# A change to a kernel

A Trainium2 kernel in raw Bass. Each change is traced through the code before it is run; then its result is given, and at the end why.

## The inputs

From the reference program:

~~~python
kernel_name = 'mk_seq_postln_d2_jaxref_r8_5b15f9'
~~~

The reference program's inputs, by name, type and shape:

~~~text
L0_attn_x: float32 [1, 1024, 512]
L0_attn_w_attn: float32 [1536, 512]
L0_attn_w_proj: float32 [512, 512]
L0_attn_adapter_wte: float32 [10, 512]
L0_attn_gating: float32 [1]
L0_ffn_Wq: float32 [64, 512]
L0_ffn_Wr: float32 [48, 64]
L0_ffn_aux_keys: float32 [128, 64]
L0_ffn_aux_values: float32 [128, 512]
L0_ffn_Wvd: float32 [32, 512]
L0_ffn_Wvu: float32 [512, 32]
L0_ffn_Wu1: float32 [128, 512]
L0_ffn_bu1: float32 [128]
L0_ffn_Wu2: float32 [1, 128]
L0_ffn_bu2: float32 [1]
L0_ffn_gate_w1: float32 []
L0_ffn_gate_bias: float32 []
L0_ffn_log_rel: float32 [128]
L1_attn_Wq: float32 [512, 512]
L1_attn_Wk: float32 [512, 128]
L1_attn_Wv: float32 [512, 128]
L1_attn_Wo: float32 [512, 512]
L1_ffn_gate_w: float32 [1376, 512]
L1_ffn_up_w: float32 [1376, 512]
L1_ffn_down_w: float32 [512, 1376]
L1_ffn_gate_scale: float32 []
L1_ffn_up_scale: float32 []
L1_ffn_down_scale: float32 []
~~~

## The kernel

This version passes the check below. Parts that the changes do not touch are left out, as marked.

~~~python
from contextlib import ExitStack
from itertools import accumulate
import numpy as np
import concourse.bass as bass
from concourse import mybir
F32 = mybir.dt.float32
BF16 = mybir.dt.bfloat16
F32R = mybir.dt.float32r
ALU = mybir.AluOpType
ACT = mybir.ActivationFunctionType
AX = mybir.AxisListType.X
P = 128
T, C = 1024, 512
H, D = 32, 16
NT = T // P
KC = C // P
CH = T // 512
R = 4
NG = H // R
KV1 = 8
NPART = 3
# ... lines 22 to 25 left out
ADP = 10
HPT = P // D
AW = HPT * ADP
BOT, RDIM, NSLOT, VB, HU = 64, 48, 128, 32, 128
# ... lines 30 to 34 left out
NPB = 4
NS, NK = 6, 3
M_X, M_XT, M_V, M_O, M_S = 0, 16384, 32768, 49152, 81920
M_P, M_VG, M_W, M_F, M_SMALL, M_ID = 131072, 147456, 155648, 180224, 196608, 207040
# ... lines 39 to 41 left out
def view(arena, offset, dims, dtype=F32, parts=P):
    n = int(np.prod(dims))
    size = 4 if dtype == F32 else 2
    assert offset % 4 == 0 and (n * size) % 4 == 0
    ap = arena[0:parts, offset // 4:offset // 4 + n * size // 4]
    if dtype != F32:
        ap = ap.bitcast(dtype)
    if len(dims) > 1:
        names = "abcd"[:len(dims)]
        ap = ap.rearrange(f"p ({' '.join(names)}) -> p {' '.join(names)}",
                          **{k: int(v) for k, v in zip(names, dims)})
    return ap
class Chain:
    def __init__(self, engine, semaphore):
        self.engine, self.semaphore, self.count = engine, semaphore, 0
    def __call__(self, instruction):
        self.later(instruction)
        self.all()
    def later(self, instruction):
        self.count += 1
        instruction.then_inc(self.semaphore, 1)
    def all(self):
        self.engine.wait_ge(self.semaphore, self.count)
def build(nc, d, out):
    with ExitStack() as stack:
        base = -(-nc.sbuf_base // 32) * 32
        stack.enter_context(nc.sbuf_tensor("fence", [P, MAP_END // 4], F32))
        def at(name, offset, shape, dtype=F32):
            return nc.alloc_sbuf_tensor_at(name, shape, dtype, offset=base + offset)
        x_tok = at("x_tok", M_X, [P, NT, C])
        xT = at("xT", M_XT, [P, KC, T])
        v_tok = at("v_tok", M_V, [P, NT, C])
        arena_o = at("arena_o", M_O, [P, 8192])
# ... lines 75 to 78 left out
        arena_w = at("arena_w", M_W, [P, 6144])
        arena_f = at("arena_f", M_F, [P, 4096])
        small = at("small", M_SMALL, [P, 2600])
        ident = at("ident", M_ID, [P, P])
# ... lines 83 to 85 left out
        wv0_hl = [at(f"wv0_{n}", M_S + 24576 * n + 16384, [P, KC, C], F32R) for n in range(2)]
        x0_hl = [at("x0_h", M_XT, [P, KC, T], F32R), at("x0_l", M_X, [P, KC, T], F32R)]
# ... lines 88 to 90 left out
        wo_hl = [[at(f"wo{n}_h", M_W + 16384, [P, KC, C], F32R),
# ... lines 92 to 94 left out
        psum = stack.enter_context(nc.psum_tensor("psum", [P, 8, 512], F32))
        q_parts = [nc.dram_tensor(f"q_parts{n}", [H, NPART, D, T], BF16, kind="Internal").ap()
                   for n in range(2)]
        k_parts = [nc.dram_tensor(f"k_parts{n}", [NPART, D, h, T], BF16, kind="Internal").ap()
# ... lines 99 to 104 left out
        wvu_b = view(small, 4288, [C], parts=VB)
# ... lines 106 to 110 left out
        bu2, gate_w1, gate_bias, gating, s_gate, s_up, s_down = (scal[:, n:n + 1] for n in range(7))
        ones = view(small, 8932, [P])
        eps = view(small, 9444, [1])
        ad = dict(
            a_rep=view(arena_f, 8192, [KC, AW]),
            ak_bd=view(arena_f, 9472, [KC, AW]),
# ... lines 117 to 123 stand in the diff
        load_and_project(nc, d, 0, dict(
            ad=ad, stacked=stacked,
            x_tok=x_tok, v_tok=v_tok, arena_o=arena_o, arena_p=arena_p, arena_w=arena_w,
            arena_f=arena_f, ident=ident, ident_b=ident_b, maskb=maskb, psum=psum, v_grp=v_grp,
            w_hl=w0_hl, wv_hl=wv0_hl, x_hl=x0_hl, q_parts=q_parts[0], k_parts=k_parts[0], ones=ones, eps=eps,
            small_loads=[
                (wq_b, d["f_wqT"]), (wr_b, d["f_wrT"]), (akey_b, d["f_akeyT"]), (av_b, d["f_avT"]),
                (wvd_b, d["f_wvdT"]), (wvu_b, d["f_wvuT"]), (wu1_b, d["f_wu1T"]),
                (wu2_b, d["f_wu2T"]), (bu1_b, d["f_bu1"]), (logrel_b, d["f_logrel"]),
                *[(scal[:, n:n + 1], d[k]) for n, k in enumerate(
                    ["f_bu2", "f_gate_w1", "f_gate_bias", "gating", "s_gate", "s_up", "s_down"])],
# ... lines 135 to 142 stand in the diff
        finish_attention(nc, 0, d, x_loaded, x_tok, xT, ad["y"], arena_o, arena_s, w1_raw, wo[1],
                         wo_hl[0], yT_hl, ident, eps, psum, None, None)
        lookup(nc, x_tok, xT, arena_o, arena_s, arena_p, w1_raw, w1_hl, x1_hl, ident, ones, eps, psum,
               wq_b, wr_b, akey_b, av_b, wvd_b, wvu_b, wu1_b, wu2_b, bu1_b, logrel_b,
               bu2, gate_w1, gate_bias, wo[1], wo_hl[1])
        att = Phase(nc, "att1", recycle=True)
        stacked = StackedOperands(att, 1, arena_s, q_parts[1], k_parts[1])
        load_and_project(nc, d, 1, dict(
            stacked=stacked,
            x_tok=x_tok, v_tok=v_tok, arena_o=arena_o, arena_p=arena_p, arena_w=arena_w,
            arena_f=arena_f, ident=ident, ident_b=ident_b, maskb=maskb, psum=psum, v_grp=v_grp,
            w_hl=w1_hl, x_hl=x1_hl, q_parts=q_parts[1], k_parts=k_parts[1], ones=ones, eps=eps,
            small_loads=[]))
# ... lines 156 to 160 left out
class Phase:
    def __init__(self, nc, name, recycle=False):
        self.nc, self.name, self.stack, self.sems = nc, name, ExitStack(), []
        self.recycle = recycle
    def __enter__(self):
        return self
    def sem(self, name):
        self.sems.append(self.nc.alloc_semaphore(f"{self.name}_{name}"))
        return self.sems[-1]
    def block(self):
        return self.stack.enter_context(self.nc.Block())
    def __exit__(self, *what):
        self.stack.__exit__(*what)
        if self.recycle and what[0] is None:
            self.nc.clear_and_free_semaphores(self.sems)
            self.nc.all_engine_barrier()
def products(pe, out, lhs, rhs, before=None):
    for k in range(KC):
        if before:
            before(k)
        for n, (i, j) in enumerate(((0, 0), (0, 1), (1, 0))):
            last = pe.matmul(out, lhs[i](k), rhs[j](k), start=k + n == 0, stop=k == KC - 1 and n == 2)
    return last
def load_and_project(nc, d, layer, m):
# ... lines 185 to 191 left out
    q_rot = view(m["arena_o"], 0, [KC, T])
    raw = view(m["arena_o"], 16384, [2, 512])
# ... lines 194 to 196 left out
    psum, v_tok, (wh, wl), (xh, xl) = m["psum"], m["v_tok"], m["w_hl"], m["x_hl"]
# ... lines 198 to 209 left out
    units = units + keys if layer == 0 else keys + sorted(units, key=lambda u: u[1])
    pieces = []
    if layer == 0:
        pieces += [(kind, k, 0) for k in range(KC) for kind in "xw"]
        for kind, n0 in (("x", 512), ("w", C), ("w", 2 * C)):
            pieces += [(kind, k, n0) for k in range(KC)]
    batches = [(n, n + 2) for n in range(0, 2 * KC, 2)] \
        + [(n, n + KC) for n in range(2 * KC, len(pieces), KC)]
    def batch_of(n):
        return next(b for b, (first, end) in enumerate(batches) if first <= n < end)
    def cut_of(piece):
        kind, k, n0 = piece
        if kind == "w" and n0 == 2 * C:
# ... lines 223 to 236 stand in the diff
        return q_rot[:, t, 512 * c:512 * c + 512] if kind == "q" else k_rot[:, n % 2, :]
    with Phase(nc, f"proj{layer}") as ph:
        aux_loaded, tables = ph.sem("aux_loaded"), [ph.sem(f"tables{c}") for c in range(CH)]
        rot_loaded = ph.sem("rot_loaded")
        proj_ready, raw_ready, rot_ready = ph.sem("proj_ready"), ph.sem("raw_ready"), ph.sem("rot_ready")
        cos_ready, sin_ready, sum_ready = ph.sem("cos_ready"), ph.sem("sin_ready"), ph.sem("sum_ready")
        hi_ready, res_ready, mid_ready = ph.sem("hi_ready"), ph.sem("res_ready"), ph.sem("mid_ready")
        lo_ready = ph.sem("lo_ready")
        stored = [ph.sem(f"stored{s}") for s in range(NPB)]
# ... lines 246 to 251 stand in the diff
        @block.sync
        def _(sp):
            def load_tables(c):
                cs = slice(512 * c, 512 * c + 512)
                sp.dma_start(cos[:, cs], d[f"cos{layer}"][:, cs]).then_inc(tables[c], 16)
                sp.dma_start(sin[:, cs], d[f"sin{layer}"][:, cs]).then_inc(tables[c], 16)
            for n, (kind, k, n0) in enumerate(pieces):
# ... lines 259 to 262 left out
                sp.dma_start(cut_of(pieces[n])[0], src[P * k:P * k + P, n0:n0 + 512])\
# ... lines 264 to 268 left out
            if layer == 0:
                sp.dma_start(ad["a_rep"], d["a_repT"].rearrange("(k p) n -> p k n", p=P))\
                    .then_inc(ad_loaded, 16)
                sp.dma_start(ad["hm_k"], d["hm_k"]).then_inc(ad_loaded, 16)
                sp.dma_start(ad["hm_v"], d["hm_v"]).then_inc(ad_loaded, 16)
                n_aux = 0
                for dst, src in ((m["ident"][:, :], d["ident"]),
# ... lines 276 to 279 left out
                    sp.dma_start(dst, src).then_inc(aux_loaded, 16)
                    n_aux += 1
            for n, (kind, t, c) in enumerate(units):
                sp.wait_ge(lo_ready, n + 1)
                for j in range(NPART):
                    hs, cs = slice(HPT * t, HPT * t + HPT), slice(512 * c, 512 * c + 512)
                    sp.dma_start(m["q_parts"][hs, j, :, cs] if kind == "q" else
                                 m["k_parts"][j, :, hs, cs].rearrange("d h t -> h d t"),
                                 part(n, j)).then_inc(stored[n % NPB], 16)
                if layer == 1 and n == 6:
                    for s in range(NPB):
                        sp.wait_ge(stored[s], 16 * NPART)
                    m["stacked"].load_first(sp)
# ... lines 293 to 298 stand in the diff
            def rotate(n):
                pe.wait_ge(raw_ready, n + 1)
                if n == 0:
                    pe.wait_ge(rot_loaded, 16)
                if n >= 2:
# ... lines 304 to 318 stand in the diff
                    pe.wait_ge(cut_l, KC * ((2 if c == 0 else 3) if kind == "q" else 4))
                col = (0 if kind == "q" else C) + P * t
                products(pe, psum[:, n % 2, :],
                         [lambda k, a=a: a[:, k, col:col + P] for a in (wh, wl)],
                         [lambda k, a=a: a[:, k, 512 * c:512 * c + 512] for a in (xh, xl)],
                         (lambda k: pe.wait_ge(cut_l, 2 * k + 2)) if layer == 0 and n == 0 else None)\
# ... lines 325 to 345 stand in the diff
                         [lambda k, a=a: a[:, k, C + nk * P:n_out] for a in (wh, wl)],
                         [lambda k, a=a: a[:, k, 512 * c:512 * c + 512] for a in (xh, xl)])\
                    .then_inc(v_ready, 1)
            for c in range(CH):
                pe.wait_ge(v_copied, c + 1)
                for t in range(4):
                    last = pe.transpose(psum[:, 6 + c, P * t:P * t + P],
                                        v_T[:, c, P * t:P * t + P], m["ident"][:, :])
                last.then_inc(v_ready, 1)
        @block.scalar
        def _(act):
            def high(n):
                act.wait_ge(sum_ready, n + 1)
                if n >= NPB:
                    act.wait_ge(stored[n % NPB], 16 * NPART * (n // NPB))
                act.copy(part(n, 0), rotated(n)).then_inc(hi_ready, 1)
            def mid(n):
                act.wait_ge(res_ready, n + 1)
                act.copy(part(n, 1), t_cos[:, n % 2, :]).then_inc(mid_ready, 1)
            def cut_high(n):
                first, end = batches[batch_of(n)]
                act.wait_ge(arrived[batch_of(n)], 16 * (end - first))
                raw_piece, h, _ = cut_of(pieces[n])
# ... lines 369 to 377 stand in the diff
                if n >= 2:
                    mid(n - 2)
                act.wait_ge(proj_ready, n + 1)
                if n >= 2:
                    act.wait_ge(rot_ready, n - 1)
                    act.wait_ge(cos_ready, n - 1)
# ... lines 384 to 396 stand in the diff
            for c in range(CH if layer == 1 else 0):
                act.wait_ge(v_ready, CH + c + 1)
                act.copy(v_tok[:, 4 * c:4 * c + 4, 0:P],
                         psum[:, 6 + c, :].rearrange("p (t f) -> p t f", f=P)).then_inc(v_copied, 1)
        @block.vector
        def _(dve):
            def low(n):
# ... lines 404 to 409 stand in the diff
                dve.tensor_tensor(lo, raw_piece, h.bitcast(F32), ALU.subtract).then_inc(cut_l, 1)
            for n in range(min(len(pieces), 2 * KC)):
                cut_low(n)
            for n, (kind, t, c) in enumerate(units):
# ... lines 414 to 422 left out
                dve.tensor_tensor(t_cos[:, n % 2, :], raw[:, n % 2, :],
                                  cos[:, 512 * c:512 * c + 512], ALU.mult).then_inc(cos_ready, 1)
                dve.wait_ge(rot_ready, n + 1)
                if n >= 2:
# ... lines 427 to 449 stand in the diff
                pool.memset(m["v_grp"][:, :, :, :, D:VW], 1.0).then_inc(consts, 1)
                pool.memset(m["ones"], 1.0).then_inc(consts, 1)
                pool.memset(m["eps"], EPS).then_inc(consts, 1)
                pool.memset(m["maskb"][:, :], 0.0).then_inc(consts, 1)
                pool.memset(m["ident_b"][:, :], 0.0).then_inc(consts, 1)
                pool.wait_ge(consts, 5)
                pool.affine_select(out=m["maskb"][:, :], in_=m["maskb"][:, :], compare_op=ALU.is_ge,
                                   fill=-BIG, base=0, pattern=[[-1, P]], channel_multiplier=1)\
                    .then_inc(consts, 1)
                pool.affine_select(out=m["ident_b"][:, :], in_=m["ident_b"][:, :],
                                   compare_op=ALU.not_equal, fill=1.0, base=0, pattern=[[-1, P]],
                                   channel_multiplier=1).then_inc(consts, 1)
                pool.wait_ge(consts, 7)
            for n, (kind, t, c) in enumerate(units):
                s = n % 2
                pool.wait_ge(cos_ready, n + 1)
                pool.wait_ge(sin_ready, n + 1)
                if kind == "k" and n >= 2:
                    pool.wait_ge(hi_ready, n - 1)
                pool.tensor_tensor(rotated(n), t_cos[:, s, :], t_sin[:, s, :], ALU.add)\
                    .then_inc(sum_ready, 1)
                pool.wait_ge(sum_ready, n + 1)
# ... lines 472 to 556 stand in the diff
            .then_inc(cut, 1)
class StackedOperands:
    def __init__(self, ph, layer, arena_s, q_parts, k_parts):
# ... lines 560 to 566 left out
    def wait_stored(self, engine):
        for sem, value in self.stored:
            engine.wait_ge(sem, value)
# ... lines 570 to 576 left out
    def load_k(self, sp, g, c, copies=range(6)):
        cs = slice(512 * c, 512 * c + 512)
        dst = self.k[:, g % NK, :].rearrange("p (h t) -> p h t", t=T)
        for kp, rows in enumerate(((0, 1, 2), (3, 4), (5,))):
            heads = self.k_parts[kp, :, self.kr * g:self.kr * g + self.kr, cs]
# ... lines 582 to 589 left out
            for j in rows:
                if j in copies:
                    sp.dma_start(dst[D * j:D * j + D, :, cs], heads).then_inc(self.k_loaded[g % NK][c], 16)
    def load_first(self, sp):
        self.load_q(sp, 0)
        self.load_k(sp, 0, 0)
        self.load_q(sp, 1)
        self.load_k(sp, 0, 1)
def attention(nc, layer, phase, stacked, arena_o, arena_p, arena_x, v_tok, v_grp, ident_b, maskb,
              psum, x_load=None, ad=None, ident=None):
    q_st, k_st, q_loaded, k_loaded, kr = stacked.q, stacked.k, stacked.q_loaded, stacked.k_loaded, stacked.kr
    scale = float(D) ** -0.5
# ... lines 602 to 612 left out
    def pieces(u):
        c = steps[u][0]
        out = []
        for i in range(4):
            for kc in range(c):
                out += [(i, (r,), kc, 512) for r in range(R)]
            heads = [(0, 1), (2, 3)] if i < 2 else [(r,) for r in range(R)]
# ... lines 620 to 638 left out
    blocks = [(u, kt) for u, (c, _) in enumerate(steps) for kt in range(n_tiles[c])]
    def first_column(c, kt):
        return max(0, P * kt - 512 * c)
    with phase as ph, ExitStack() as own:
        mx = own.enter_context(nc.sbuf_tensor(f"mx{layer}", [P, 2, CH, R * 4], F32))
        md = own.enter_context(nc.sbuf_tensor(f"md{layer}", [P, R * 4], F32))
        mst = own.enter_context(nc.sbuf_tensor(f"mst{layer}", [P, 2, NPART, R * 4], BF16))
        mT = own.enter_context(nc.sbuf_tensor(f"mT{layer}", [NPART * R * 4, 2, P], BF16))
        max_loaded = [ph.sem(f"max_loaded{s}") for s in range(NS)]
        qk_ready, qk_taken = ph.sem("qk_ready"), ph.sem("qk_taken")
        max_joined, max_high, max_ready = ph.sem("max_joined"), ph.sem("max_high"), ph.sem("max_ready")
        max_rest, max_mid, rows = ph.sem("max_rest"), ph.sem("max_mid"), ph.sem("rows")
        scores_ready, exp_ready = ph.sem("scores_ready"), ph.sem("exp_ready")
# ... lines 652 to 659 stand in the diff
            if layer == 1:
                stacked.wait_stored(sp)
            stacked.load_q(sp, 2)
            for c in range(CH):
                stacked.load_k(sp, 1, c)
            stacked.load_q(sp, 3)
            stacked.load_q(sp, 4)
            for g in range(-1, NG - 1):
                base = first_exp[CH * g + CH]
                for c in range(CH):
                    for n in range(2 if g + NK < NG else 0):
                        if g >= 0 or c + n:
                            sp.wait_ge(scores_ready, 2 * (base + 4 * c + 2 * n))
                        stacked.load_k(sp, g + NK, c, range(3 * n, 3 * n + 3))
                for u, at in ((CH * g + 1 + NS, 9), (CH * g + CH + NS, 17)):
                    if u < NU:
                        sp.wait_ge(scores_ready, 2 * (base + at))
                        stacked.load_q(sp, u)
                if x_load and g == NG - 3:
                    for t in range(NT):
                        sp.wait_ge(scores_ready, 2 * (base + 2 * t + 2))
                        sp.dma_start(x_load[0][:, t, :], x_load[1][:, t, :]).then_inc(x_load[2], 16)
        @block.tensor
        def _(pe):
            def entry(number, b, what):
# ... lines 685 to 694 left out
                i, heads, kc, width = what
                g, c = divmod(b, CH)
                if number == first_entry[b]:
                    pe.wait_ge(q_loaded[b % NS], 48 * (b // NS + 1))
                    pe.wait_ge(k_loaded[g % NK][c], stacked.k_count * (g // NK + 1))
# ... lines 700 to 711 left out
            def scores(u, kt, p):
# ... lines 713 to 715 left out
                if ad and n == 0:
                    pe.wait_ge(turn_taken, NT)
                    pe.wait_ge(y_copied, NT)
# ... lines 719 to 722 left out
                for t in range(2):
# ... lines 724 to 727 left out
                    pe.matmul(psum[:, 2 * (n % 2) + t, o:512], k_st[0:KM, g % NK, at:at + P],
                                     q_st[0:KM, u % NS, 512 * r + o:512 * r + 512], start=True, stop=True)\
                        .then_inc(scores_ready, 1)
# ... lines 731 to 754 left out
                    issued += 1
            def adapter_turn(n):
                if n >= 2:
# ... lines 758 to 764 stand in the diff
                pe.wait_ge(turn_taken, n + 1)
                if n >= 2:
                    pe.wait_ge(y_copied, n - 1)
                for t in range(KC):
                    last = pe.matmul(psum[:, 2 + n % 2, P * t:P * t + P], ad["pT"][:, n % 2, t, :],
                                     ad["av_bd"][:, t, :], start=True, stop=True)
                last.then_inc(y_ready, 1)
# ... lines 772 to 798 left out
        def _(act):
            def exp(u, b):
# ... lines 801 to 804 left out
                for t in range(2):
                    act.wait_ge(scores_ready, 2 * n + t + 1)
                    act.activation(pr[n % NP_RING][:, t, o:512], psum[:, 2 * (n % 2) + t, o:512],
                                   ACT.Exp, scale=scale).then_inc(exp_ready, 1)
            def copy_o(u):
                c, g = steps[u]
                act.wait_ge(pv_done, first_exp[u + 1])
                act.copy(o_raw[:, g, 512 * c:512 * c + 512], psum[:, 6, :]).then_inc(o_copied, 1)
# ... lines 813 to 816 left out
            for n in range(NT if ad else 0):
                act.wait_ge(turn_ready, n + 1)
                if n >= 2:
                    act.wait_ge(y_ready, n - 1)
                act.copy(ad["pT"][:, n % 2, :, :], psum[0:AW, n % 2, :].rearrange(
                    "p (t q) -> p t q", q=P)).then_inc(turn_taken, 1)
# ... lines 823 to 837 left out
        def _(dve):
# ... lines 839 to 842 left out
            for b in range(NU + 1):
                if b == NU:
                    join_max(b - 1)
                for n, what in enumerate(lists[b]):
# ... lines 847 to 851 left out
                    if what == "T":
# ... lines 853 to 855 left out
                        dve.tensor_copy(mT[:, u % 2, :], psum[0:NPART * R * 4, bank, 0:P // 2].bitcast(BF16)).then_inc(qk_taken, 1)
                        continue
                    i, heads, kc, width = what
# ... lines 859 to 867 left out
        def _(pool):
            def load_v(g):
                if g >= 2:
                    pool.wait_ge(pv_done, first_exp[CH * g - CH])
                pool.tensor_copy(v_grp[:, g % 2, :, 0:kr, 0:D],
                                 v_tok[:, :, vw * g:vw * g + vw]
                                 .rearrange("p t (r f) -> p t r f", f=D)).then_inc(vg_ready, 1)
            def split_max(u):
# ... lines 876 to 885 left out
                pool.tensor_tensor(md[:, :], m, high, ALU.subtract).then_inc(max_rest, 1)
# ... lines 887 to 889 left out
                pool.tensor_tensor(low, md[:, :], mid, ALU.subtract).then_inc(max_ready, 1)
# ... lines 891 to 895 left out
            for u, (c, g) in enumerate(steps):
                for b in range(2 * n_tiles[c]):
                    while split < NU and min(first_entry[split + 1] + 3, first_entry[NU]) \
                            <= issued_by(u, max(0, 2 * b - 4)):
                        split_max(split)
# ... lines 901 to 906 stand in the diff
                    o = first_column(c, b // 2)
                    pool.wait_ge(exp_ready, 2 * n + 2)
                    tri = pr[n % NP_RING][:, :, o:o + P]
# ... lines 910 to 916 left out
def norm_apply(dve, link, dst, src, stats):
    link(dve.reciprocal(stats[:, 8:9], stats[:, 8:9]))
    return dve.tensor_scalar(dst, src, stats[:, 6:7], stats[:, 8:9], ALU.subtract, ALU.mult)
def finish_attention(nc, layer, d, x_loaded, x_tok, xT, y_ad, arena_o, arena_s, w_next, wo_next,
# ... lines 921 to 926 left out
    with Phase(nc, f"fin{layer}") as ph:
        chain_s, next_loaded = ph.sem("chain"), ph.sem("next_loaded")
        oT_ready, y_ready, yT_ready, yT_copied = (ph.sem(n) for n in
# ... lines 930 to 934 left out
        block = ph.block()
        @block.sync
        def _(sp):
            if layer == 1:
                ff.prefetch(sp, d)
            if layer == 0:
                sp.dma_start(w_next, d["w1"].rearrange("(k p) n -> p k n", p=P)).then_inc(next_loaded, 16)
                sp.dma_start(wo_next, d["wo1"].rearrange("(k p) n -> p k n", p=P))\
                    .then_inc(next_loaded, 16)
                sp.wait_ge(next_loaded, 32)
        if layer == 1:
            @block.gpsimd
            def _(pool):
                for i in range(2):
                    ff.cut_high(pool, pool.tensor_copy, i)
                    ff.cut_low(pool, i)
        @block.tensor
        def _(pe):
            for s in range(NT + 4):
                if s < NT:
                    t = s
                    if t >= 2:
                        pe.wait_ge(y_ready, t - 1)
# ... lines 958 to 990 left out
        def _(act):
            for s in range(NT + 4):
                if 0 <= s - 1 < NT:
                    t = s - 1
                    act.wait_ge(yT_ready, t + 1)
                    if t >= 2:
                        act.wait_ge(z_ready, t - 1)
                    act.copy(yT_hl[0][:, t % 2, :, :], psum[:, 4, :].rearrange("p (k q) -> p k q", q=P))\
                        .then_inc(yT_copied, 1)
                if 0 <= s - 2 < NT:
                    t = s - 2
                    act.wait_ge(var_ready, t + 1)
                    norm_root(act, stats[:, t % 2, :], eps).then_inc(dev_ready, 1)
                if 0 <= s - 4 < NT:
                    t = s - 4
                    act.wait_ge(xT_ready, t + 1)
                    dst = xT if layer == 0 else x_hl[0]
                    act.copy(dst[:, :, P * t:P * t + P], psum[:, 6 + t % 2, :].rearrange("p (k q) -> p k q", q=P))\
                        .then_inc(xT_copied, 1)
                    if layer == 1 and t in (3, 5):
                        ff.weigh(act, (t - 3) // 2)
        @block.vector
        def _(dve):
# ... lines 1014 to 1063 left out
def lookup(nc, x_tok, xT, arena_o, arena_s, arena_p, w_raw, w_hl, x_hl, ident, ones, eps, psum,
# ... lines 1065 to 1070 left out
    at = view(arena_o, 16384, [NT, NSLOT])
# ... lines 1072 to 1079 left out
    mxs, sums, _, lv, learned, gate, tmp, tmp2 = n8
# ... lines 1081 to 1087 left out
    with Phase(nc, "lookup") as ph:
# ... lines 1089 to 1093 left out
        shifted, exped, wT_ready, wT_copied = (ph.sem(n) for n in
# ... lines 1095 to 1101 left out
        chain_s, g_in, g_out = ph.sem("chain"), ph.sem("g_in"), ph.sem("g_out")
        row_var, dev_ready = ph.sem("row_var"), ph.sem("dev_ready")
        xT_cut, w_cut, wo_cut = ph.sem("xT_cut"), ph.sem("w_cut"), ph.sem("wo_cut")
        block = ph.block()
        @block.gpsimd
        def _(pool):
            cut_weights(pool, w_cut, w_raw, w_hl)
            cut_weights(pool, wo_cut, wo_raw, wo_hl)
            for t in range(NT):
                pool.wait_ge(xT_copied, 2 * t + 2)
                pool.tensor_tensor(x_hl[1][:, :, P * t:P * t + P], x_T[:, t % 2, :, :],
                                   x_hl[0][:, :, P * t:P * t + P].bitcast(F32), ALU.subtract)\
                    .then_inc(xT_cut, 1)
        @block.tensor
        def _(pe):
# ... lines 1117 to 1176 left out
        def _(act):
# ... lines 1178 to 1202 left out
            for s in range(NT + 3):
                if s < NT:
# ... lines 1205 to 1208 left out
                    act.activation(aux[:, t % 2, :], psum[:, 2 + t % 2, :], ACT.Copy,
                                   scale=gate[:, t:t + 1]).then_inc(aux_ready, 1)
# ... lines 1211 to 1223 left out
        def _(dve):
# ... lines 1225 to 1242 left out
            ps = [psum[:, 2 * n:2 * n + 2, :].rearrange("p b (t n) -> p (b t) n", n=NSLOT) for n in range(2)]
# ... lines 1244 to 1294 left out
        self.raw = at("ff_raw", M_RAW, [P, 2, 2 * KC * P])
# ... lines 1296 to 1340 left out
def swiglu(nc, d, x_tok, x_hl, ff, s_gate, s_up, s_down, ones, eps, psum, out):
    rows = [min(P, INTER - P * i) for i in range(NI)]
    with Phase(nc, "swiglu") as ph:
        chain_s, stored = ph.sem("chain"), ph.sem("stored")
# ... lines 1345 to 1354 left out
        block = ph.block()
        @block.sync
        def _(sp):
            for i in range(2, NI):
                sp.wait_ge(w_low, i - 1)
                ff.load_in(sp, d, i)
                if i == 3:
                    ff.load_out(sp, d)
            for t in range(NT):
                sp.wait_ge(x_ready, t + 1)
                sp.dma_start(out[P * t:P * t + P, :], x_tok[:, t, :]).then_inc(stored, 16)
            sp.wait_ge(stored, 16 * NT)
        @block.tensor
        def _(pe):
# ... lines 1369 to 1379 left out
            for i in range(NI):
# ... lines 1381 to 1383 left out
                for c in range(CH):
# ... lines 1385 to 1387 left out
                    def products(a, b, ks):
                        for u in range(2):
                            for k in ks:
                                col = P * (KC * u + k)
                                last = pe.matmul(psum[0:rows[i], 2 * (n % 3) + u, :],
                                                 ff.w_hl[a][:, i % 2, col:col + rows[i]],
                                                 x_hl[b][:, k, 512 * c:512 * c + 512],
                                                 start=(a, b, k) == (0, 0, 0),
                                                 stop=(a, b, k) == (0, 1, KC - 1))
                        return last
# ... lines 1398 to 1431 left out
        def _(act):
            def high(n):
                act.wait_ge(prod_ready, n + 1)
                src, h, _ = product(n)
# ... lines 1436 to 1449 left out
            for n in range(CH * NI):
# ... lines 1451 to 1454 left out
                act.activation(ff.silu[0:rows[i], n % 2, :], psum[0:rows[i], 2 * (n % 3), :], ACT.Silu,
                               scale=s_gate[0:rows[i], :]).then_inc(silu_ready, 1)
# ... lines 1457 to 1475 left out
        def _(dve):
# ... lines 1477 to 1515 left out
        def _(pool):
            pool.wait_ge(ff.wd_arrived, 32)
            for i in range(NI):
                if i:
                    pool.wait_ge(probed, 2 * i)
                pool.tensor_copy(ff.probe[0:rows[i], :], ff.wd_raw[0:rows[i], i, :]).then_inc(probed, 1)
                pool.wait_ge(probed, 2 * i + 1)
                if i >= 2:
                    pool.wait_ge(out_weighed, i - 1)
                pool.tensor_tensor(ff.probe_low[i % 2][0:rows[i], :], ff.wd_raw[0:rows[i], i, :],
                                   ff.probe[0:rows[i], :].bitcast(F32), ALU.subtract).then_inc(probed, 1)
# ... lines 1527 to 1541 left out
    hm_k = (np.arange(P)[:, None] // D == np.arange(HPT)[None]).astype(np.float32)
    hm_v = (np.arange(HPT * ADP)[:, None] // ADP == np.arange(HPT)[None]).astype(np.float32)
# ... lines 1544 to 1548 left out
    tiles = lambda w: np.ascontiguousarray(w.reshape(KC, P, -1).transpose(1, 0, 2).reshape(P, -1))
# ... lines 1550 to 1581 left out
~~~

## The check

Each version is built for the chip and then run in the instruction-level simulator with its race detector on. The run must end, and the outputs must be finite and agree with the reference within bounds. A version can fail by a data race, a semaphore race, a deadlock, NaN or inf, wrong values, a read of memory that it has not written, or a refusal by the build. The simulator fills memory that was never written with NaN and refuses most reads of bytes that still belong to an earlier tile.

## Change 1, to the kernel above

~~~diff
--- before.py
+++ after.py
@@ -117,7 +117,11 @@
             av_bd=view(arena_f, 10752, [KC, P], parts=AW),
             hm_k=view(arena_f, 12800, [HPT]),
             hm_v=view(arena_f, 12832, [HPT], parts=AW),
-            mx=view(arena_f, 12864, [NT // 2, H]),
+            mx=view(arena_f, 12864, [2, H]),
+            prob=[view(arena_w, 16384 + 2560 * n, [2, H * ADP]) for n in range(3)]
+            + [view(arena_f, 13376, [2, H * ADP])],
+            pT=view(arena_o, 16384 + 10240, [2, KC, P], parts=AW),
+            gating=gating,
             y=view(arena_w, 0, [NT, C]))
         att = Phase(nc, "att0", recycle=True)
         stacked = StackedOperands(att, 0, arena_s, q_parts[0], k_parts[0])
@@ -135,8 +139,7 @@
             ]))
         x_loaded = nc.alloc_semaphore("x_loaded")
         wo = [view(arena_f, 8192 * n, [KC, C]) for n in range(2)]
-        adapter(nc, d, ad, x_loaded, x_tok, v_tok, wv0_hl, x0_hl, arena_o, ident, gating, psum, stacked,
-                wo[0], wo_hl[0])
+        ad["wo"], ad["wo_hl"] = wo[0], wo_hl[0]
         attention(nc, 0, att, stacked, arena_o, arena_p, arena_x, v_tok, v_grp, ident_b, maskb, psum,
                   (x_tok[:, :, :], d["x"].rearrange("(t p) c -> p t c", p=P), x_loaded), ad, ident)
         w1_raw = view(v_tok[:, :, :].rearrange("p t c -> p (t c)"), 0, [KC, C + 2 * P])
@@ -223,14 +226,14 @@
             return [w[:, k, n0:n0 + 512], *[a[:, k, :] for a in m["wv_hl"]]]
         return [a[:, k, n0:n0 + 512] for a in ((x_raw, xh, xl) if kind == "x" else (w, wh, wl))]
     n_units = len(units)
-    v_after = {n_units - 5: 0, n_units - 3: 1, n_units - 2: 3, n_units - 1: 5} if layer == 0 else {}
-    early = sorted(v_after)
     def cuts(n):
         if layer == 1:
             return ()
         if n < 2:
             return 2 * KC + 2 * n, 2 * KC + 2 * n + 1
         return (3 * KC + n - 2,) if 3 * KC + n - 2 < len(pieces) else ()
+    V_TILES = (0, 1, 3, 5, 7, 2, 4, 6)
+    V_FREE = 5
     ad = m["ad"] if layer == 0 else None
     def rotated(n):
         kind, t, c = units[n]
@@ -246,6 +249,8 @@
         if layer == 0:
             consts, cut_h, cut_l = ph.sem("consts"), ph.sem("cut_h"), ph.sem("cut_l")
             ad_loaded, ad_ready, ad_spread = ph.sem("ad_loaded"), ph.sem("ad_ready"), ph.sem("ad_spread")
+            scores_ready, shifted, exped, prob_ready, chain_s = (
+                ph.sem(name) for name in ("scores_ready", "shifted", "exped", "prob_ready", "chain"))
         v_ready, v_copied = ph.sem("v_ready"), ph.sem("v_copied")
         arrived = [ph.sem(f"arrived{n}") for n in range(len(batches) if layer == 0 else 0)]
         block = ph.block()
@@ -293,6 +298,9 @@
             m["stacked"].stored = [(sem, 16 * NPART * len(range(s, n_units, NPB)))
                                    for s, sem in enumerate(stored)]
             if layer == 0:
+                sp.wait_ge(proj_ready, n_units)
+                m["stacked"].wait_stored(sp)
+                m["stacked"].load_first(sp)
                 sp.wait_ge(aux_loaded, 16 * n_aux)
         @block.tensor
         def _(pe):
@@ -304,15 +312,40 @@
                     pe.wait_ge(sin_ready, n - 1)
                 pe.matmul(psum[:, 2 + n % 2, :], rot, raw[:, n % 2, :], start=True, stop=True)\
                     .then_inc(rot_ready, 1)
+            def adapter_keys(t):
+                pe.wait_ge(ad_loaded, 48)
+                for k in range(KC):
+                    last = pe.matmul(psum[:, 6, ADP * t:ADP * t + ADP],
+                                     w[:, k, C + P * t:C + P * t + P], ad["a_rep"][:, k, 0:ADP],
+                                     start=k == 0, stop=k == KC - 1)
+                if t == KC - 1:
+                    last.then_inc(ad_ready, 1)
+            def adapter_rows():
+                pe.wait_ge(cut_l, len(pieces))
+                for k in range(KC):
+                    last = pe.matmul(psum[0:AW, 7, :], ad["a_rep"][:, k, :], w[:, k, 2 * C:3 * C],
+                                     start=k == 0, stop=k == KC - 1)
+                last.then_inc(ad_ready, 1)
+            def adapter_scores(r):
+                if r == 0:
+                    pe.wait_ge(ad_spread, 2)
+                    pe.wait_ge(sum_ready, KC * CH)
+                else:
+                    pe.wait_ge(shifted, r)
+                for i in range(2):
+                    tok = P * (2 * r + i)
+                    for t in range(KC):
+                        last = pe.matmul(psum[:, 6 + i, AW * t:AW * t + AW], q_rot[:, t, tok:tok + P],
+                                         ad["ak_bd"][:, t, :], start=True, stop=True)
+                last.then_inc(scores_ready, 1)
+            def value_tile(i):
+                if i >= 2:
+                    pe.wait_ge(v_copied, i - 1)
+                tok = P * V_TILES[i]
+                products(pe, psum[:, 4 + i % 2, :],
+                         [lambda k, a=a: a[:, k, tok:tok + P] for a in (xh, xl)],
+                         [lambda k, a=a: a[:, k, :] for a in m["wv_hl"]]).then_inc(v_ready, 1)
             for n, (kind, t, c) in enumerate(units):
-                if layer == 0 and n == n_units - 2:
-                    pe.wait_ge(ad_loaded, 48)
-                    pe.wait_ge(cut_l, len(pieces))
-                    for t_k in range(KC):
-                        for k in range(KC):
-                            pe.matmul(psum[:, 6, ADP * t_k:ADP * t_k + ADP],
-                                      w[:, k, C + P * t_k:C + P * t_k + P], ad["a_rep"][:, k, 0:ADP],
-                                      start=k == 0, stop=k == KC - 1)
                 if n >= 2:
                     pe.wait_ge(raw_ready, n - 1)
                 if layer == 0 and n > 0:
@@ -325,21 +358,22 @@
                     .then_inc(proj_ready, 1)
                 if n >= 1:
                     rotate(n - 1)
-                if n in early:
-                    at = early.index(n)
-                    if at >= 2:
-                        pe.wait_ge(v_copied, at - 1)
-                    pe.wait_ge(cut_l, len(pieces))
-                    tile = v_after[n]
-                    products(pe, psum[:, 4 + at % 2, :],
-                             [lambda k, a=a: a[:, k, P * tile:P * tile + P] for a in (xh, xl)],
-                             [lambda k, a=a: a[:, k, :] for a in m["wv_hl"]]).then_inc(v_ready, 1)
+                if layer == 0 and n in (8, 9):
+                    adapter_keys(2 * n - 16)
+                    adapter_keys(2 * n - 15)
+                if layer == 0 and n == 10:
+                    adapter_rows()
+                if layer == 0 and n in (11, 13):
+                    adapter_scores((n - 11) // 2)
+                if layer == 0 and n >= 12:
+                    value_tile(n - 12)
             rotate(n_units - 1)
             if layer == 0:
-                for k in range(KC):
-                    last = pe.matmul(psum[0:AW, 7, :], ad["a_rep"][:, k, :], w[:, k, 2 * C:3 * C],
-                                     start=k == 0, stop=k == KC - 1)
-                last.then_inc(ad_ready, 1)
+                adapter_scores(2)
+                value_tile(4)
+                adapter_scores(3)
+                for i in range(5, NT):
+                    value_tile(i)
                 return
             for c in range(CH):
                 products(pe, psum[:, 4 + c, :],
@@ -369,9 +403,15 @@
                 act.copy(h, raw_piece).then_inc(cut_h, 1)
             for n in range(min(len(pieces), 2 * KC)):
                 cut_high(n)
-            def copy_v(n):
-                act.wait_ge(v_ready, early.index(n) + 1)
-                act.copy(v_tok[:, v_after[n], :], psum[:, 4 + early.index(n) % 2, :]).then_inc(v_copied, 1)
+            def copy_value(i):
+                act.wait_ge(v_ready, i + 1)
+                if i == V_FREE:
+                    for s in (2, 3):
+                        act.wait_ge(stored[s], 16 * NPART * len(range(s, n_units, NPB)))
+                act.copy(v_tok[:, V_TILES[i], :], psum[:, 4 + i % 2, :]).then_inc(v_copied, 1)
+            def adapter_exp(r):
+                act.wait_ge(shifted, r + 1)
+                act.activation(ad["prob"][r], ad["prob"][r], ACT.Exp, scale=float(C) ** -0.5).then_inc(exped, 1)
             for n in range(n_units):
                 for piece in cuts(n):
                     cut_high(piece)
@@ -384,13 +424,20 @@
                 act.copy(raw[:, n % 2, :], psum[:, n % 2, :]).then_inc(raw_ready, 1)
                 if n >= 1:
                     high(n - 1)
-                if n - 1 in early:
-                    copy_v(n - 1)
+                if layer == 0 and n >= 13:
+                    copy_value(n - 13)
+                if layer == 0 and n in (12, 14):
+                    adapter_exp((n - 12) // 2)
             mid(n_units - 2)
             high(n_units - 1)
             mid(n_units - 1)
             if layer == 0:
-                copy_v(n_units - 1)
+                copy_value(3)
+                adapter_exp(2)
+                copy_value(4)
+                adapter_exp(3)
+                for i in range(5, NT):
+                    copy_value(i)
             for c in range(CH if layer == 1 else 0):
                 act.wait_ge(v_ready, c + 1)
                 act.copy(v_T[:, c, :], psum[:, 4 + c, :]).then_inc(v_copied, 1)
@@ -404,6 +451,44 @@
                 dve.wait_ge(mid_ready, n + 1)
                 dve.tensor_tensor(part(n, 2), t_cos[:, n % 2, :], part(n, 1),
                                   ALU.subtract).then_inc(lo_ready, 1)
+            link = Chain(dve, chain_s) if layer == 0 else None
+            def spread_keys():
+                dve.wait_ge(ad_loaded, 48)
+                dve.wait_ge(ad_ready, 1)
+                dve.tensor_tensor(
+                    ad["ak_bd"].rearrange("p t (h a) -> p t h a", a=ADP),
+                    psum[:, 6, 0:KC * ADP].rearrange("p (t o a) -> p t o a", o=1, a=ADP)
+                    .broadcast_to([P, KC, HPT, ADP]),
+                    ad["hm_k"].rearrange("p (t h a) -> p t h a", t=1, a=1)
+                    .broadcast_to([P, KC, HPT, ADP]), ALU.mult).then_inc(ad_spread, 1)
+            def spread_rows():
+                dve.wait_ge(ad_ready, 2)
+                dve.tensor_tensor(
+                    ad["av_bd"].rearrange("p t (h f) -> p t h f", f=D),
+                    psum[0:AW, 7, :].rearrange("p (t h f) -> p t h f", h=HPT, f=D),
+                    ad["hm_v"].rearrange("p (t h f) -> p t h f", t=1, f=1)
+                    .broadcast_to([AW, KC, HPT, D]), ALU.mult).then_inc(ad_spread, 1)
+            def heads(a):
+                return a.rearrange("p t (h a) -> p t h a", a=ADP)
+            def shift_scores(r):
+                dve.wait_ge(scores_ready, r + 1)
+                if r:
+                    dve.wait_ge(prob_ready, r)
+                ps, mx, wide = heads(psum[:, 6:8, 0:H * ADP]), ad["mx"], [P, 2, H, ADP]
+                link(dve.tensor_reduce(mx, ps, AX, ALU.max))
+                dve.tensor_tensor(heads(ad["prob"][r]), ps, mx.rearrange("p t (h o) -> p t h o", o=1)
+                                  .broadcast_to(wide), ALU.subtract).then_inc(shifted, 1)
+            def probabilities(r):
+                dve.wait_ge(exped, r + 1)
+                dve.wait_ge(shifted, r + 1)
+                if r == 0:
+                    dve.wait_ge(aux_loaded, 16 * (2 + len(m["small_loads"])))
+                prob, mx, wide = heads(ad["prob"][r]), ad["mx"], [P, 2, H, ADP]
+                link(dve.tensor_reduce(mx, prob, AX, ALU.add))
+                link(dve.reciprocal(mx, mx))
+                link(dve.tensor_scalar(mx, mx, ad["gating"], None, ALU.mult))
+                dve.tensor_tensor(prob, prob, mx.rearrange("p t (h o) -> p t h o", o=1)
+                                  .broadcast_to(wide), ALU.mult).then_inc(prob_ready, 1)
             def cut_low(n):
                 dve.wait_ge(cut_h, n + 1)
                 raw_piece, h, lo = cut_of(pieces[n])
@@ -427,23 +512,20 @@
                     dve.wait_ge(sum_ready, n - 1)
                 dve.tensor_tensor(t_sin[:, n % 2, :], psum[:, 2 + n % 2, :],
                                   sin[:, 512 * c:512 * c + 512], ALU.mult).then_inc(sin_ready, 1)
+                if layer == 0 and n == 9:
+                    spread_keys()
+                if layer == 0 and n == 10:
+                    spread_rows()
+                if layer == 0 and n in (13, 15):
+                    probabilities((n - 13) // 2)
+                if layer == 0 and n in (11, 13):
+                    shift_scores((n - 11) // 2)
             low(n_units - 2)
             low(n_units - 1)
             if layer == 0:
-                dve.wait_ge(ad_loaded, 48)
-                dve.wait_ge(ad_ready, 1)
-                dve.tensor_tensor(
-                    ad["ak_bd"].rearrange("p t (h a) -> p t h a", a=ADP),
-                    psum[:, 6, 0:KC * ADP].rearrange("p (t o a) -> p t o a", o=1, a=ADP)
-                    .broadcast_to([P, KC, HPT, ADP]),
-                    ad["hm_k"].rearrange("p (t h a) -> p t h a", t=1, a=1)
-                    .broadcast_to([P, KC, HPT, ADP]), ALU.mult).then_inc(ad_spread, 1)
-                dve.tensor_tensor(
-                    ad["av_bd"].rearrange("p t (h f) -> p t h f", f=D),
-                    psum[0:AW, 7, :].rearrange("p (t h f) -> p t h f", h=HPT, f=D),
-                    ad["hm_v"].rearrange("p (t h f) -> p t h f", t=1, f=1)
-                    .broadcast_to([AW, KC, HPT, D]), ALU.mult).then_inc(ad_spread, 1)
-                dve.wait_ge(ad_spread, 2)
+                for r in (2, 3):
+                    shift_scores(r)
+                    probabilities(r)
         @block.gpsimd
         def _(pool):
             if layer == 0:
@@ -472,85 +554,8 @@
                 pool.wait_ge(hi_ready, n + 1)
                 pool.tensor_tensor(t_cos[:, s, :], rotated(n), part(n, 0), ALU.subtract)\
                     .then_inc(res_ready, 1)
-def adapter(nc, d, ad, x_loaded, x_tok, v_tok, wv_hl, x_hl, arena_o, ident, gating, psum, stacked,
-            wo_raw, wo_hl):
-    q_rot = view(arena_o, 0, [KC, T])
-    HT = NT // 2
-    prob = [view(arena_o, 16384 + 5120 * n, [HT, H * ADP]) for n in range(2)]
-    mx = ad["mx"]
-    ad["prob"] = prob
-    ad["pT"] = view(arena_o, 16384 + 10240, [2, KC, P], parts=AW)
-    order = [("scores", 0), ("V", 0), ("V", 1), ("scores", 1), ("V", 2), ("V", 3)]
-    tiles = (7, 2, 4, 6)
-    def heads(a):
-        return a.rearrange("p t (h a) -> p t h a", a=ADP)
-    with Phase(nc, "adapter") as ph:
-        wo_cut = ph.sem("wo_cut")
-        scores_ready, shifted, exped, prob_ready = (ph.sem(n) for n in
-                                                    ("scores_ready", "shifted", "exped", "prob_ready"))
-        turn_ready, turn_taken = ph.sem("turn_ready"), ph.sem("turn_taken")
-        chain_s = ph.sem("chain")
-        block = ph.block()
-        @block.sync
-        def _(sp):
-            stacked.wait_stored(sp)
-            stacked.load_first(sp)
-        @block.gpsimd
-        def _(pool):
-            cut_weights(pool, wo_cut, wo_raw, wo_hl)
-        @block.tensor
-        def _(pe):
-            for what, n in order:
-                if what == "scores":
-                    if n:
-                        pe.wait_ge(shifted, n)
-                    for i in range(HT):
-                        tok = P * (HT * n + i)
-                        for t in range(KC):
-                            last = pe.matmul(psum[:, i, AW * t:AW * t + AW], q_rot[:, t, tok:tok + P],
-                                             ad["ak_bd"][:, t, :], start=True, stop=True)
-                    last.then_inc(scores_ready, 1)
-                    continue
-                if n >= 2:
-                    pe.wait_ge(turn_taken, n - 1)
-                products(pe, psum[:, 4 + n % 2, :],
-                         [lambda k, a=a: a[:, k, P * tiles[n]:P * tiles[n] + P] for a in x_hl],
-                         [lambda k, a=a: a[:, k, :] for a in wv_hl]).then_inc(turn_ready, 1)
-        @block.scalar
-        def _(act):
-            for what, n in order:
-                if what == "V":
-                    act.wait_ge(turn_ready, n + 1)
-                    if n == 1:
-                        stacked.wait_stored(act)
-                    act.copy(v_tok[:, tiles[n], :], psum[:, 4 + n % 2, :]).then_inc(turn_taken, 1)
-                if what == "V" and n in (0, 2):
-                    half = n // 2
-                    act.wait_ge(shifted, half + 1)
-                    act.activation(prob[half], prob[half], ACT.Exp, scale=float(C) ** -0.5)\
-                        .then_inc(exped, 1)
-        @block.vector
-        def _(dve):
-            link = Chain(dve, chain_s)
-            for half in range(2):
-                dve.wait_ge(scores_ready, half + 1)
-                if half:
-                    dve.wait_ge(prob_ready, half)
-                ps = heads(psum[:, 0:HT, 0:H * ADP])
-                wide = [P, HT, H, ADP]
-                prob_h = heads(prob[half])
-                link(dve.tensor_reduce(mx, ps, AX, ALU.max))
-                dve.tensor_tensor(prob_h, ps, mx.rearrange("p t (h o) -> p t h o", o=1)
-                                  .broadcast_to(wide), ALU.subtract).then_inc(shifted, 1)
-                dve.wait_ge(exped, half + 1)
-                dve.wait_ge(shifted, half + 1)
-                link(dve.tensor_reduce(mx, prob_h, AX, ALU.add))
-                link(dve.reciprocal(mx, mx))
-                link(dve.tensor_scalar(mx, mx, gating, None, ALU.mult))
-                dve.tensor_tensor(prob_h, prob_h, mx.rearrange("p t (h o) -> p t h o", o=1)
-                                  .broadcast_to(wide), ALU.mult).then_inc(prob_ready, 1)
-def cut_weights(pool, cut, raw, hl):
-    for k in range(KC):
+def cut_weights(pool, cut, raw, hl, ks=range(KC)):
+    for k in ks:
         pool.tensor_copy(hl[0][:, k, :], raw[:, k, :]).then_inc(cut, 1)
         pool.wait_ge(cut, 2 * k + 1)
         pool.tensor_tensor(hl[1][:, k, :], raw[:, k, :], hl[0][:, k, :].bitcast(F32), ALU.subtract)\
@@ -652,8 +657,8 @@
         masked, pv_done = ph.sem("masked"), ph.sem("pv_done")
         o_copied, vg_ready = ph.sem("o_copied"), ph.sem("vg_ready")
         if ad:
-            turn_ready, turn_taken, y_ready, y_copied = (ph.sem(n) for n in
-                                                         ("turn_ready", "turn_taken", "y_ready", "y_copied"))
+            turn_ready, turn_taken, y_ready, y_copied, wo_cut = (
+                ph.sem(n) for n in ("turn_ready", "turn_taken", "y_ready", "y_copied", "wo_cut"))
         block = ph.block()
         @block.sync
         def _(sp):
@@ -758,7 +763,7 @@
                     pe.wait_ge(turn_taken, n - 1)
                 for t in range(KC):
                     last = pe.transpose(psum[0:AW, n % 2, P * t:P * t + P],
-                                        ad["prob"][n // (NT // 2)][:, n % (NT // 2), AW * t:AW * t + AW],
+                                        ad["prob"][n // 2][:, n % 2, AW * t:AW * t + AW],
                                         ident[:, :])
                 last.then_inc(turn_ready, 1)
             def adapter_values(n):
@@ -901,6 +906,9 @@
                         split += 1
                     if c == 1 and b == 0 and g + 1 < NG:
                         load_v(g + 1)
+                    if ad and c == 1 and b == 1 and 1 <= g <= KC:
+                        pool.wait_ge(y_copied, NT)
+                        cut_weights(pool, wo_cut, ad["wo"], ad["wo_hl"], (g - 1,))
                     if b < 8 * c:
                         continue
                     n = first_exp[u] + b
~~~

### Trace

Step 1. Hunks in order.
- Hunk 1: `mx` shrinks to `[2, H]`. Three `prob` views go into arena_w and one into arena_f. `pT` and `gating` are placed in `ad`.
- Hunk 2: the `adapter` call goes; `wo`, `wo_hl` enter `ad`.
- Hunk 3: `V_TILES`, `V_FREE` replace `v_after`.
- Hunk 4: five new semaphores in proj0.
- Hunk 5: SP issues `load_first` inside proj0.
- Hunks 6-7: PE gains adapter_keys (bank 6), adapter_rows (bank 7), adapter_scores (banks 6, 7) and value_tile (banks 4, 5).
- Hunks 8-9: ACT gains copy_value and adapter_exp.
- Hunks 10-11: DVE gains the spreads, shift_scores and probabilities.
- Hunk 12: the `adapter` phase is removed and `cut_weights` gains `ks`.
- Hunks 13-15: att0 gains `wo_cut`, `prob` is indexed by `n // 2, n % 2`, and Pool cuts `wo` during g 1 to 4.

Step 2. Space. `mx` occupies arena_f 12864 to 13120. `prob[3]` occupies 13376 to 13376+2560 = 15936, under 16384. `prob[0..2]` occupy arena_w 16384 to 24064, under 24576. `y` covers arena_w 0 to 16384, so it is disjoint from `prob`.

Step 3. Does `prob[0]` destroy raw weights that are still needed? The reads at `w[:, k, 2 * C:3 * C]` suggest that raw `w` fills arena_w, [4, 1536] fp32, so `prob[0]` lies over rows k=2 and k=3. The readers are the cuts, adapter_keys and adapter_rows. There are 20 pieces: 8 at the start, 8-9 at n=0, 10-11 at n=1, then 12 at n=2 up to 19 at n=9. adapter_rows waits `cut_l >= 20`, and ACT's cut reads precede `cut_h`, on which DVE waits. The first `prob[0]` write is shift_scores(0) at n=11. It follows spread_rows' `dve.wait_ge(ad_ready, 2)`, and matmuls complete in order, so the last weight read is over. The unit products read `wh`, `wl`, not `w`.

Step 4. Is `w` present when adapter_keys(0) reads it at n=8? Layer 0 runs eight q units and then eight k units. Unit 8 is kind "k", so PE has waited `cut_l >= 16`, which covers pieces 12 to 15 (columns C to 2C). `a_rep` is covered by `ad_loaded` 48. Keys 0, 1 run at n=8 and 2, 3 at n=9, the last raising `ad_ready` to 1; adapter_rows raises it to 2.

Step 5. Banks 6 and 7. scores(0) overwrites the key and row products after `ad_spread` 2, so both DVE reads are done. scores(r) waits `shifted >= r`, raised by the last PSUM reader of round r-1. The reduce before that reader is linked. Each score matmul is a complete start/stop group, so clearing a bank's bits harms nothing. The q data are all there: `sum_ready >= 8` is the eight q units. Round r, i covers token tile 2r+i, which matches `prob[n // 2][:, n % 2]`.

Step 6. Banks 4 and 5. value_tile(i) waits `v_copied >= i-1`, so tile 2 waits for copy 0 of the same bank, and tile 7 waits for 6 copies (0 to 5). The rotations and projections stay in banks 0 to 3.

Step 7. `v_tok` overwrites. Tiles 0, 1, 3, 5 are copied at n=13, 14, 15 and after the loop, no earlier than before. Tile 7 is copied after `mid(15)` and after PE's rotate(15). Its earlier contents appear to be raw x, all cut before value_tile(0) by the `cut_l` 20 wait. Tiles 2, 4, 6 wait for `stored[2]` and `stored[3]` at 16*3*4 = 192. The layout of `part` is left out. Two slots of three 1024-byte parts make 6144 bytes, exactly three tiles. 192 is the full total, so the DMA warning about partial counts does not apply. Each store follows `lo_ready`, which follows the Pool, ACT and DVE accesses to that part.

Step 8. `mx` and `prob` on DVE. The order is shift 0, prob 0, shift 1, prob 1, and so on. shift(r) waits `prob_ready >= r`, so the final multiply has read `mx`. probabilities(r) waits `shifted` and `exped` at r+1. The chained operations use `link`, so the same-engine read-after-write that the Trainium skill's VectorE page warns about is fenced.

Step 9. Is `gating` loaded? The wait is `aux_loaded >= 16 * (2 + len(small_loads))`. If more than 2 extra loads shared the semaphore, the count could be met early. The Trainium skill's DMA page says that concurrent DMAs can fill one another's counts. Lines 276 to 279 are left out. The visible needs are `ident` and the raw `wo[0]`, which the old adapter read without any wait of its own; that makes two plus the small loads. This agrees with the total but is not proven.

Step 10. Deadlock at the ends. PE n=11: scores(0) needs DVE n=10's `spread_rows`, which needs rotate(10), issued just before. DVE n=11 needs rotate(11) at PE n=12, which needs ACT's raw copy 11; that does not depend on shift. ACT n=12 does raw, high(11), then exp(0), which needs shift(0); DVE reaches that after rotate(11). DVE n=13 waits rotate(13) at PE n=14, behind value_tile(1) and scores(1), both of whose waits are met. value_tile(2) at n=14 needs copy 0 from ACT n=13. exp(1) at ACT n=14 needs shift(1) from DVE n=13.

Step 11. The tail. PE: rotate(15), scores(2) with `shifted` 2, value_tile(4) with `v_copied` 3 from ACT n=15, then scores(3) needing `shifted` 3. DVE: low(14), low(15), which need only ACT's mids, then shift(2). ACT: copy 3, exp(2), copy 4, exp(3). shift(3) needs prob(2), hence exp(2) only. Tiles 5, 6, 7 need copies 3, 4, 5. No cycle forms.

Step 12. SP's early `load_first`. It writes k slot 0 (M_S 0 to 8192) and q slots 0, 1 (24576 to 32768), taking 4096 bytes per q slot and 8192 per k slot. These overlap `w0_hl`, whose last reader is unit 15's product. `sp.wait_ge(proj_ready, n_units)` closes that. `wv0_hl` at 16384 and 40960 is untouched while value tiles still run. `wait_stored` orders the DRAM reads, and `stored` is assigned just above it.

Step 13. The postponed weight cut. `wo0_h` lies at M_W + 16384, exactly over `prob[0..2]`. Pool waits `y_copied >= NT` first, and the eighth y copy follows all eight transposes of `prob`. Each of g=1..4 has one trip with c==1, b==1, so k=0..3 in order and the waits 1, 3, 5, 7 fit. The trip sits before `if b < 8 * c: continue`. PE already needs `y_copied` NT before its first attention score, so Pool adds no cycle. `wo_l` is in a left-out line; it formerly had to survive all of attention, so no buffer of the old attention shares it. Raw `wo[0]` in arena_f 0 to 8192 must now live until g=4, and no printed attention access but the cut itself writes it; what `arena_x` covers is left out.

Step 14. Semaphores and operands. Adapter's eight go and six are added. Pool touches only SBUF in the moved cuts. The new DVE operations have at most one PSUM tensor input.

Step 15. Weighing. No fault appears in the printed lines. The riskiest new access is the `prob` rings over raw weights and later under `wo0_h`, closed by `dve.wait_ge(ad_ready, 2)` and `pool.wait_ge(y_copied, NT)`. The remaining doubts are the hidden length of the aux list and the lifetime of raw `wo[0]`. The forecast is a pass.

Verdict before the run: it passes the check (chance of passing: 83 in 100).

### Result

The version passed the check. It also gave the right result on a Trainium2 chip.

## Why change 1 passed

A near version failed with a data race:

~~~text
RaceCondition: Single-core race (core 0)
READ(small_59) without proper synchronization with prior op WRITE(small_59) that updates proj0_aux_loaded to 256, but this READ only waited on proj0_aux_loaded >= 0. The prior op is SDMA packets on HWDGE queue of SP (qSPDynamicHW) engines 0,1,2,3,4,5,6,7,8,9,10,11,12,13,14,15 (#43 on engine 0).
Prior Instruction I-127 :  SP DMACopy out=[dt.float32@small_59_set+2229:[[2600, 128], [1, 1]]] in=[dt.float32@in_gating_set:[[1, 128], [1, 1]]] queue=qSPDynamicHW mode=Copy oob_is_err=True cce_op=AluOpType.bypass single_packet=False ant_dge_precooked=True  update:S[proj0_aux_loaded]+=16
[cut]
~~~

From that version to this one:

~~~diff
--- before.py
+++ after.py
@@ -482,4 +482,6 @@
                 dve.wait_ge(exped, r + 1)
                 dve.wait_ge(shifted, r + 1)
+                if r == 0:
+                    dve.wait_ge(aux_loaded, 16 * (2 + len(m["small_loads"])))
                 prob, mx, wide = heads(ad["prob"][r]), ad["mx"], [P, 2, H, ADP]
                 link(dve.tensor_reduce(mx, prob, AX, ALU.add))
~~~

The easiest place to break is the per-partition scalar `gating`. The old `adapter` phase read it after the proj0 block, in which SP ends with `sp.wait_ge(aux_loaded, 16 * n_aux)`. The change moves the read into proj0's own DVE stream. That SP wait does not order it there.

The line that replaces the protection is `dve.wait_ge(aux_loaded, 16 * (2 + len(m["small_loads"])))`. It stands before `link(dve.tensor_scalar(mx, mx, ad["gating"], None, ALU.mult))`. `small_loads` holds 10 + 7 = 17 entries, so the wait is for 304.

The near version lacks only this wait. Its message names the DMA from `in_gating_set`, which brings `proj0_aux_loaded` to 256, and a read that waited only on `>= 0`. `gating` is entry 14, so 256 / 16 = 16 means that two loads precede the list, as the `2` assumes.

The rule comes from the message and the DMA page: the read must be ordered after the completion of the load. SP issues these loads before its unit loop, so the new wait closes no cycle. That nothing follows the list in the aux loop is likely; those lines are left out.

The reused bytes also hold. DVE writes `prob[0]` only after `dve.wait_ge(ad_ready, 2)`, and Pool cuts `wo` only after `pool.wait_ge(y_copied, NT)`.

The trace in hindsight. The forecast was right. Step 9 decided it: it found the `aux_loaded` wait and left its count open. The near message supports the `2`, since 16 loads up to `gating` are 2 + 14.

Step 13 is false in "exactly over `prob[0..2]`": the three buffers take 3 * 2560 = 7680 bytes, while `wo0_h` takes 8192. The ordering argument survives.

Steps 3, 7, 9, 12 and 13 rested partly on left-out lines: the raw weight layout, `part`, the rest of the aux list, `w0_hl`, and `wo_l` with `arena_x`. The pass shows no fault in these on the run made. It does not print the layouts or the total of `n_aux`. The separate chip run gave the right result.

To carry over. When a phase is merged into the one before it, list each operand that was protected only by the end of the earlier block, small scalars included, and check that the new reader is ordered after the completion of its load, by its own wait or through an engine that waited.
